# A change to a kernel

A Trainium2 kernel in Tile for eight cores. Each change is traced through the code before it is run; then its result is given, and at the end why.

## The inputs

From the reference program:

~~~python
kernel_name = 'mk_conv_preact_d2_conv_nhwc32_3b29c3'
_drawn_inputs = setup_float32
def setup_float32(seed: int = 0):
    np.random.seed(seed)
    _w = jnp.asarray
    def _rec_inputs():
        import jax
        import jax.numpy as jnp
        _gk = jax.random.key(0)
        x = -7.109e-05 + 0.9999 * jax.random.normal(jax.random.fold_in(_gk, 1), (8, 512, 512, 32), jnp.float32)
        return x
    x = _rec_inputs()
    def _L0_conv_setup():
        import jax, jax.numpy as jnp
        import numpy as np
        B, H, Wd, C = (8, 512, 512, 32)
        MODES = 32
        key = jax.random.key(0)
        k1, k2 = jax.random.split(key)
        x = jax.random.normal(k1, (B, H, Wd, C), dtype=jnp.float32)
        scale = (2.0 / (C + C)) ** 0.5
        W = jax.random.normal(k2, (MODES, MODES, C, C), dtype=jnp.float32) * scale
        return {'x': x, 'W': W}
    _L0_conv_all = _L0_conv_setup()
    _L0_conv_in = {k: v for k, v in _L0_conv_all.items() if k in ('W', )}
    del _L0_conv_all
    def _L1_conv_setup():
        import jax, jax.numpy as jnp
        import numpy as np
        from jax import lax
        K = 5
        PAD = K - 1
        PAD_L = PAD // 2
        PAD_R = PAD - PAD_L
        def _mvcnn_down(inputs, w, b):
            kernel = jnp.transpose(w[:, :, 0, :], (1, 0, 2))
            def conv_row(x):
                return lax.conv_general_dilated(x, kernel, window_strides=(1,), padding=[(PAD_L, PAD_R)], dimension_numbers=('NWC', 'WIO', 'NWC'))
            rows = jnp.transpose(inputs, (1, 0, 2, 3))
            def step(carry, row):
                x = row + carry
                r = jax.nn.relu(conv_row(x) + b)
                return (r, r)
            init = jnp.zeros_like(rows[0])
            _, out_rows = lax.scan(step, init, rows)
            return jnp.transpose(out_rows, (1, 0, 2, 3))
        key = jax.random.key(0)
        k1, k2 = jax.random.split(key)
        B, H, W, C = (16, 256, 256, 32)
        inputs = jax.random.normal(k1, (B, H, W, C), dtype=jnp.float32)
        w = jax.random.normal(k2, (C, K, 1, C), dtype=jnp.float32) * 0.05
        b = jnp.zeros((C,), dtype=jnp.float32)
        return {'inputs': inputs, 'w': w, 'b': b}
    _L1_conv_all = _L1_conv_setup()
    _L1_conv_in = {k: v for k, v in _L1_conv_all.items() if k in ('w', 'b', )}
    del _L1_conv_all
    return {
        "x": x,
        "L0_conv_W": _L0_conv_in["W"],
        "L1_conv_w": _L1_conv_in["w"],
        "L1_conv_b": _L1_conv_in["b"],
    }
def setup_float32(seed=0):
    import zlib
    import numpy as np
    out = dict(_drawn_inputs(seed))
    spreads = {'L1_conv_b': (0.0, 0.1)}
    factors = {}
    for name, (base, spread) in spreads.items():
        noise = np.random.default_rng([zlib.crc32(name.encode()), seed]).standard_normal(out[name].shape)
        drawn = base * np.exp(spread * noise) if base else spread * noise
        out[name] = jnp.asarray(drawn.astype(out[name].dtype))
    for name, factor in factors.items():
        out[name] = (out[name] * factor).astype(out[name].dtype)
    return out
def setup_inputs():
    return {k: jnp.asarray(v).astype(jnp.bfloat16) for k, v in setup_float32(0).items()}
~~~

## The kernel

This version passes the check below.

~~~python
import numpy as np
import ml_dtypes
from concourse import mybir
import concourse.bass as bass
from concourse.libnrt import logical_to_physical_core_id, get_dma_mask_from_physical
BF = mybir.dt.bfloat16
FP = mybir.dt.float32
ALU = mybir.AluOpType
ACTF = mybir.ActivationFunctionType
ET = mybir.EngineType
H = 512
N = 512 * 512
CR = 4
NCH = H // CR
RING = 4
SLOTS = 5
ND = 4
UR = 32
TB = 8
NPRE0, NPRE = 2, 8
DEPTH = 2
EPS = 1e-5
def input_shard_spec():
    return {
        "x": (("core_a", "core_b", "hbm"), None, None, None),
        "L0_conv_W": (("core_a", "core_b", "hbm"), None, None, None),
    }
def _consts():
    b16 = ml_dtypes.bfloat16
    k = np.arange(32)
    t = np.arange(512)
    ang = 2 * np.pi * ((t[:, None] * k[None, :]) % 512) / 512.0
    cos, sin = np.cos(ang), np.sin(ang)
    F = np.stack([cos, -sin], -1).reshape(4, 128, 64).transpose(1, 0, 2)
    Gre = np.stack([cos, -sin], -1)
    Gim = np.stack([sin, cos], -1)
    G = np.stack([Gre, Gim], 1).reshape(4, 128, 2, 64).transpose(1, 0, 2, 3)
    a = np.where(k == 0, 1.0, 2.0) / N
    Rt = np.concatenate([(cos * a).T, (sin * a).T], 0)
    Rt = Rt.reshape(64, 64, 2, 4).transpose(0, 2, 1, 3)
    E = np.stack([cos, -sin], -1).reshape(512, 64).T
    E2 = np.zeros((128, 2, 512))
    E2[:64, 0] = E
    E2[64:, 1] = E
    I = np.eye(128)
    c = np.arange(128) % 32
    D = (c[:, None] == c[None, :]).astype(float)
    A = (c[:, None] // 2 == c[None, :] // 2).astype(np.float32) / (2.0 * N)
    J = np.zeros((128, 64))
    J[2 * k + 1, 2 * k] = -1.0
    J[2 * k, 2 * k + 1] = 1.0
    JE = J[:64] @ E[:, :UR]
    JE = np.concatenate([JE, JE], 0)
    cb = lambda v: np.ascontiguousarray(v.reshape(v.shape[0], -1)).astype(b16)
    keep = np.concatenate([cb(E2), cb(I)], 1)
    return keep, np.concatenate([cb(F), cb(G), cb(D), cb(J), cb(JE)], 1), cb(Rt), A
def kernel(tc, ins, outs):
    nc = tc.nc
    x, W, cw, cbias = ins["x"], ins["L0_conv_W"], ins["L1_conv_w"], ins["L1_conv_b"]
    out = outs[0]
    PE, ACT, DVE, SP, g = nc.tensor, nc.scalar, nc.vector, nc.sync, nc.gpsimd
    ost = nc.alloc_sbuf_tensor("ost", [128, RING, 512], BF)
    rcv = [nc.alloc_sbuf_tensor(f"rcv{i}", [128, 7, 512], BF) for i in range(SLOTS)]
    ready = nc.alloc_semaphore("ready")
    sent = [nc.alloc_semaphore(f"sent{i}") for i in range(RING)]
    arrive = [nc.alloc_semaphore(f"arrive{i}") for i in range(SLOTS)]
    credit = [nc.alloc_semaphore(f"credit{i}") for i in range(SLOTS)]
    csent = nc.alloc_semaphore("csent")
    stored = nc.alloc_semaphore("stored")
    dsem = tc.alloc_semaphore("dsem", fresh=True)
    keep_np, big_np, rt_np, f32_np = _consts()
    keep_d = nc.inline_tensor(keep_np, "ckeep")
    big_d = nc.inline_tensor(big_np, "cbig")
    rt_d = nc.inline_tensor(rt_np, "crt")
    f32_d = nc.inline_tensor(f32_np, "cf32")
    import contextlib
    with contextlib.ExitStack() as st:
        cpool = st.enter_context(tc.sbuf_pool(name="const", bufs=1))
        xpool = st.enter_context(tc.sbuf_pool(name="x", bufs=1))
        keep = cpool.tile([128, keep_np.shape[1]], BF, name="keep")
        E2 = keep[:, 0:1024].rearrange("p (a b) -> p a b", a=2)
        I = keep[:, 1024:1152]
        ones_t = cpool.tile([128, 128], BF, name="ones")
        ones = ones_t[:]
        W3 = cpool.tile([128, 3, 128], BF, name="W3")
        kapD = cpool.tile([128, 128], BF, name="kapD")
        bb = cpool.tile([128, 1], BF, name="bb")
        bf = cpool.tile([128, 1], FP, name="bf")
        sm = [cpool.tile([128, 8], FP, name=f"sm{i}") for i in range(4)]
        sct = cpool.tile([128, 24], FP, name="sct")
        sc = [sct[:, i:i + 1] for i in range(24)]
        S2 = cpool.tile([128, 128], BF, name="S2")
        hib = cpool.tile([128, 1], BF, name="hib")
        uL = [cpool.tile([128, 76], BF, name=f"uL{i}") for i in range(2)]
        uR = [cpool.tile([128, 76], BF, name=f"uR{i}") for i in range(2)]
        epool = st.enter_context(tc.sbuf_pool(name="early", bufs=1))
        xbt = [epool.tile([128, 4096], BF, name="xb0")]
        rrp = st.enter_context(tc.sbuf_pool(name="rr", bufs=2))
        ptmp = tc.sbuf_pool(name="tmpc", bufs=1)
        flat = lambda t: t.rearrange("p a b -> p (a b)")
        wmine = flat(rcv[4][:, 0:2])
        Ysb = flat(rcv[4][0:64, 2:4])
        XB = flat(rcv[3][:, 0:4]).rearrange("p (a b c d) -> p a b c d", a=8, b=32, c=4)
        junk = rcv[3][:, 4]
        Yd = rcv[2][:, 4].rearrange("p (a b c) -> p a b c", a=8, b=32)
        Agg, diag, onesf = [rcv[2][:, i, 0:256].bitcast(FP) for i in range(3)]
        Z = flat(ost[:]).rearrange("p (r k c) -> p r k c", r=2, k=32)
        xt = {}
        xv = x[0].rearrange("(hc h) w c -> hc h (w c)", h=128)
        x0p = [xpool.tile([128, 8192], BF, name=f"x0p{i}") for i in range(2)]
        for wc in range(4):
            xt[0, wc] = x0p[wc // 2][:, (wc % 2) * 4096:(wc % 2) * 4096 + 4096]
            for hc in range(1, 4):
                xt[hc, wc] = xpool.tile([128, 4096], BF, name=f"x{hc}_{wc}")[:]
        tp_ = ptmp.__enter__()
        big = tp_.tile([128, 256], BF, name="big")[:]
        bg2 = flat(rcv[0][:, 0:2])[:, 0:big_np.shape[1] - 256]
        Rt = tp_.tile([64, 2, 64, 4], BF, name="Rt")
        F = big[:, 0:256].rearrange("p (a b) -> p a b", a=4)
        G = bg2[:, 0:512].rearrange("p (a r b) -> p a r b", a=4, r=2)
        D = bg2[:, 512:640]
        J = bg2[:, 640:704]
        JE = bg2[:, 704:704 + UR]
        wq = W3[:].rearrange("p a b -> p (a b)")[:, 0:160]
        M3 = rcv[0][:, 2, 0:384].rearrange("p (a b) -> p a b", a=3)
        short = [flat(rcv[3][:, 5:7]), flat(rcv[1][:, 0:2])]
        def load(wc, hc):
            SP.dma_start(out=xt[hc, wc], in_=xv[hc, :, wc * 4096:(wc + 1) * 4096])
        pW = tc.sbuf_pool(name="pW", bufs=1, side="right")
        Wsb = pW.__enter__().tile([128, 8, 1024], BF, name="Wsb")
        pa = tc.sbuf_pool(name="pa", bufs=1)
        pap = pa.__enter__()
        SP.dma_start(out=big, in_=big_d[:, 0:256])
        def loads(wc):
            for hc in range(4):
                load(wc, hc)
            if wc == 0:
                SP.dma_start(out=bg2, in_=big_d[:, 256:])
                SP.dma_start(out=keep[:], in_=keep_d[:, :])
            if wc == 3:
                SP.dma_start(out=Rt[:].rearrange("p a b c -> p (a b c)"), in_=rt_d[:, :])
        loads(0)
        st.enter_context(tc.manual_schedule(engines={ET.Pool}))
        for k in range(4):
            g.dma_start(out=wq[32 * k:32 * k + 32, :], in_=cw.rearrange("i k o c -> i (k o c)"))
            g.dma_start(out=bb[32 * k:32 * k + 32, :], in_=cbias.rearrange("(c o) -> c o", o=1))
        for k in range(4):
            g.dma_start(out=wmine[32 * k:32 * k + 32, :].rearrange("c (x d) -> c x d", d=32), in_=W[k].rearrange("x c d -> c x d"))
        g.dma_start(out=Agg, in_=f32_d[:, :])
        za = ACT.partition_id() >> 4
        zs = SP.partition_id() >> 4
        pid = SP.partition_id()
        st.enter_context(tc.manual_schedule(engines={ET.PE, ET.Activation, ET.DVE}))
        def grp(name, i):
            e = str(i.ins.engine)
            other = {"EngineType.Activation": "EngineType.DVE", "EngineType.DVE": "EngineType.Activation"}[e]
            tc.declare_no_dep(i.ins, group=name + other, reason="disjoint parts")
            tc.add_to_no_dep_group(name + e, i.ins)
        DVE.memset(ones, 1.0)
        for i in range(4):
            DVE.memset(sm[i][:], 0.0)
        for t in uL + uR:
            DVE.memset(t[:], 0.0)
        eps = sc[23]
        DVE.memset(eps, EPS)
        DVE.memset(flat(rcv[3][:, 0:4]), 0.0)
        def build_m3():
            DVE.memset(M3.rearrange("p a b -> p (a b)"), 0.0)
            DVE.tensor_copy(out=bf[:], in_=bb[:])
            for s in (-1, 0, 1):
                for ri in range(4):
                    for ro in range(4):
                        k = 4 * s + ri - ro + 2
                        if 0 <= k < 5:
                            DVE.tensor_copy(out=M3[32 * ri:32 * ri + 32, s + 1, 32 * ro:32 * ro + 32], in_=wq[32 * ri:32 * ri + 32, 32 * k:32 * k + 32])
        psX = tc.psum_pool(name="psX", bufs=1)
        ppx = psX.__enter__()
        X = ppx.tile([128, 8, 64], FP, name="X")
        SS = ppx.tile([128, 2], FP, name="st")
        psA = tc.psum_pool(name="psA", bufs=1)
        pp = psA.__enter__()
        state = {"ss": True, "x": True}
        def ssmm(s):
            for j in range(8):
                PE.matmul(SS[:, 0:1], lhsT=s[:, j * 128:(j + 1) * 128], rhs=ones[:, 0:1], start=state["ss"], stop=True, skip_group_check=True)
                state["ss"] = False
        uw = pap.tile([128, 1024], BF, name="sq", bufs=4)[:, 0:512]
        DVE.memset(uw, 0.0)
        wt = pp.tile([128, 16, UR], FP, name="xtp")
        for i in range(10):
            PE.matmul(wt[:].rearrange("p a b -> p (a b)"), lhsT=ones, rhs=uw, start=True, stop=True, skip_group_check=True)
        def stage2(wc, Z, mid=None):
            PE.matmul(SS[0:32, 1:2], lhsT=Z[:, 0, 0, :], rhs=ones[:, 0:1], start=False, stop=True, skip_group_check=True)
            for gg in range(8):
                if mid is not None and gg == 6:
                    mid()
                for ri in range(2):
                    PE.matmul(X[:, gg, :], lhsT=Z[:, ri, 4 * gg:4 * gg + 4, :].rearrange("p a b -> p (a b)"), rhs=G[:, wc, ri, :],
                              start=state["x"], stop=True, skip_group_check=True)
                    state["x"] = False
        nvar1, s1, is1, Nm = sc[2:6]
        V1, m1 = sct[:, 0:2], sc[1]
        st1 = None
        def norm1_stats():
            nonlocal st1
            DVE.tensor_copy(out=sm[0][:, 0:1], in_=SS[:, 0:1])
            DVE.tensor_copy(out=sm[0][0:32, 1:2], in_=SS[0:32, 1:2])
            st1 = ppx.tile([128, 2], FP, name="st")
            PE.matmul(st1[:], lhsT=Agg[:], rhs=sm[0][:, 0:2], start=True, stop=True)
        xb0 = xbt[0][:].rearrange("p (r q) -> p r q", q=128)
        def xtr(bk):
            t = pp.tile([128, 16, UR], FP, name="xtp")
            for i in range(16):
                q = 16 * bk + i
                PE.matmul(t[:, i], lhsT=xt[0, q // 32][:, (q % 32) * 128:(q % 32 + 1) * 128], rhs=I[:, 0:UR], start=(i == 0), stop=True, skip_group_check=True)
            return t
        def xte(bk, t):
            ACT.copy(xb0[:, :, 16 * bk:16 * bk + 16].rearrange("p r q -> p q r"), t[:])
        xtsteps = {(1, 1): 0, (1, 2): 1, (1, 3): 2, (2, 1): 3, (2, 2): 4, (2, 3): 5, (3, 1): 6, (3, 2): 7}
        pendz, pends = None, None
        for wc in range(4):
            zt = [pp.tile([128, 8, 64], FP, name="z", bufs=5) for _ in range(4)]
            for hc in range(4):
                def zmm(c0):
                    for c in range(c0, c0 + 8):
                        PE.matmul(zt[c // 8][:, c % 8, :], lhsT=xt[hc, wc][:, c::32], rhs=F[:, hc, :], start=(hc == 0 and c % 8 == 0), stop=True, skip_group_check=True)
                last = wc == 3 and hc == 3
                def sq(qt):
                    s = pap.tile([128, 1024], BF, name="sq", bufs=4)[:] if qt < 2 or last else short[qt - 2]
                    src = xt[hc, wc][:, qt * 1024:(qt + 1) * 1024]
                    if qt == 1 or (qt == 3 and not last):
                        ACT.activation(s, src, ACTF.Square)
                    else:
                        DVE.tensor_tensor(out=s, in0=src, in1=src, op=ALU.mult)
                    return s
                def add(a, b):
                    DVE.tensor_tensor(out=a, in0=a, in1=b, op=ALU.add)
                if wc == 2 and hc == 0:
                    build_m3()
                sqs = [sq(qt) for qt in range(4)]
                if not last:
                    add(sqs[0], sqs[2])
                    add(sqs[1], sqs[3])
                zmm(0)
                zmm(8)
                if hc == 0 and wc < 3:
                    loads(wc + 1)
                if pends:
                    ssmm(pends[0])
                zmm(16)
                if pends:
                    ssmm(pends[1])
                pends = sqs
                zmm(24)
                if (wc, hc) in xtsteps:
                    bk = xtsteps[wc, hc]
                    xte(bk, xtr(bk))
                if last:
                    def evac(b):
                        src = zt[b][:].rearrange("p c (k r) -> p r k c", r=2)
                        dst = Z[:, :, :, 8 * b:8 * b + 8]
                        if b < 3:
                            grp("Zw", ACT.copy(dst, src))
                        else:
                            grp("Zw", DVE.tensor_copy(out=dst, in_=src))
                    for b in range(4):
                        evac(b)
                    ssmm(sqs[0])
                    ssmm(sqs[1])
                    ssmm(sqs[2])
                    ssmm(sqs[3])
                    stage2(wc, Z, norm1_stats)
                else:
                    if pendz is not None and hc == 0:
                        stage2(*pendz)
                        pendz = None
                    if hc == 3:
                        for b in range(4):
                            src = zt[b][:].rearrange("p c (k r) -> p r k c", r=2)
                            dst = Z[:, :, :, 8 * b:8 * b + 8]
                            if b % 2 == 0:
                                ACT.copy(dst, src)
                            else:
                                DVE.tensor_copy(out=dst, in_=src)
                        pendz = (wc, Z)
        with tc.collective(replica_groups=[list(range(8))], shared_outs=[Wsb[:]], sems=1) as cc:
            (recv,) = cc.sems
            g.keepalive_nop([g.lower_ap(xt[3, 3])])
            cc.remote_dma_broadcast_einops(Wsb[:], wmine, remote_sem=recv, repeat="R p f -> S p R f")
            cc.wait_inc(recv, 16, acquire=[Wsb[:]])
        DVE.tensor_copy(out=V1, in_=st1[:])
        DVE.scalar_tensor_tensor(out=nvar1, in0=m1, scalar=m1, in1=V1[:, 0:1], op0=ALU.mult, op1=ALU.subtract)
        ACT.activation(is1, nvar1, ACTF.Sqrt, bias=eps, scale=-1.0)
        DVE.tensor_scalar(out=Nm, in0=m1, scalar1=float(N), scalar2=None, op0=ALU.mult)
        DVE.reciprocal(out=s1, in_=is1)
        psA.__exit__(None, None, None)
        psB = tc.psum_pool(name="psB", bufs=1)
        pp = psB.__enter__()
        def bank():
            return pp.tile([128, 512], FP, name="b", bufs=6)
        def warm(n):
            t = bank()
            for i in range(n):
                PE.matmul(t[:, 0:128], lhsT=ones, rhs=ones, start=True, stop=True, skip_group_check=True)
        warm(24)
        for hf in range(2):
            for j in range(4):
                q = slice(32 * j, 32 * j + 32)
                src = X[q, 4 * hf:4 * hf + 4].rearrange("p g (k r) -> p (g k) r", r=2)
                dst = XB[q, 4 * hf:4 * hf + 4, :, j, :].rearrange("p g k r -> p (g k) r")
                if j % 2 == 0:
                    grp("XBw", DVE.tensor_scalar(out=dst, in0=src, scalar1=s1[q], scalar2=None, op0=ALU.mult))
                else:
                    grp("XBw", ACT.activation(dst, src, ACTF.Copy, scale=s1[q]))
            if hf == 0:
                i_ = DVE.tensor_scalar(out=XB[0:32, 0, 0, 0, 0:1], in0=X[0:32, 0, 0:1], scalar1=Nm[0:32], scalar2=s1[0:32], op0=ALU.subtract, op1=ALU.mult)
                tc.add_to_no_dep_group("XBwEngineType.DVE", i_.ins)
        pa.__exit__(None, None, None)
        pd = tc.sbuf_pool(name="pd", bufs=1)
        pdp = pd.__enter__()
        P = [pdp.tile([64, 8, 64], BF, name=f"P{i}") for i in range(4)]
        U = pdp.tile([64, 32, UR], BF, name="U")
        DVE.memset(onesf, 1.0)
        def extract(t, dst, b, eng, j, gn):
            q = slice(32 * j, 32 * j + 32)
            s = t[q].rearrange("p (g k f e) -> p g k f e", g=2, k=8, f=4)[:, :, :, j, :]
            d = dst[q, :, 16 * b:16 * b + 16].rearrange("p k (g e) -> p g k e", e=8)
            if eng == "A":
                grp(gn, ACT.copy(d, s))
            else:
                grp(gn, DVE.tensor_copy(out=d, in_=s))
        Ydf = Yd.rearrange("p k y r -> p k (y r)")
        for b in range(4):
            t = bank()
            for i in range(2):
                for kg in range(8):
                    gg = 2 * b + i
                    PE.matmul(t[:, i * 256 + kg * 32:i * 256 + kg * 32 + 32], lhsT=Wsb[:, gg, kg * 128:(kg + 1) * 128],
                              rhs=XB[:, gg, 4 * kg:4 * kg + 4].rearrange("p a b c -> p (a b c)"), start=True, stop=True, skip_group_check=True)
            for j in range(4):
                extract(t, Ydf, b, "DADA"[j], j, "Ydw")
        pW.__exit__(None, None, None)
        pdT = tc.sbuf_pool(name="pT", bufs=1, side="right")
        pdTp = pdT.__enter__()
        T = [pdTp.tile([128, 32, 128], BF, name=f"T{i}") for i in range(2)]
        XDp = bank()
        xbv = XB.rearrange("p g (k f) y r -> p k f g (y r)", f=4)
        for j in range(4):
            PE.matmul(XDp[32 * j:32 * j + 32, :], lhsT=D[:, 32 * j:32 * j + 32], rhs=xbv[:, :, j], start=True, stop=True, skip_group_check=True)
        Yp = [bank(), bank()]
        for kg in range(8):
            PE.matmul(Yp[kg // 4][0:64, 128 * (kg % 4):128 * (kg % 4) + 128], lhsT=Yd[:, kg].rearrange("p y r -> p (y r)"), rhs=I, start=True, stop=True, skip_group_check=True)
        Yf = Ysb
        ACT.copy(Yf[:, 0:512], Yp[0][0:64])
        ACT.copy(Yf[:, 512:1024], Yp[1][0:64])
        y2 = Yd.rearrange("p k y r -> p (k y r)")
        xd2 = XDp[:]
        S = sm[1]
        DVE.scalar_tensor_tensor(out=S[0:32, 4:5], in0=y2[0:32, 0:1], scalar=0.5 / N, in1=y2[0:32, 0:1], op0=ALU.mult, op1=ALU.mult)
        DVE.scalar_tensor_tensor(out=S[0:32, 5:6], in0=y2[0:32, 1:2], scalar=-0.5 / N, in1=y2[0:32, 1:2], op0=ALU.mult, op1=ALU.mult)
        DVE.tensor_copy(out=S[0:32, 6:7], in_=y2[0:32, 0:1])
        DVE.scalar_tensor_tensor(out=junk, in0=y2, scalar=2.0 / N, in1=y2, op0=ALU.mult, op1=ALU.mult, accum_out=S[:, 2:3])
        DVE.scalar_tensor_tensor(out=junk[0:32, 0:64], in0=y2[0:32, 0:64], scalar=-1.5 / N, in1=y2[0:32, 0:64], op0=ALU.mult, op1=ALU.mult, accum_out=S[0:32, 3:4])
        DVE.scalar_tensor_tensor(out=junk, in0=xd2, scalar=4.0 / N, in1=y2, op0=ALU.mult, op1=ALU.mult, accum_out=S[:, 0:1])
        DVE.scalar_tensor_tensor(out=junk[0:32, 0:64], in0=xd2[0:32, 0:64], scalar=-2.0 / N, in1=y2[0:32, 0:64], op0=ALU.mult, op1=ALU.mult, accum_out=S[0:32, 1:2])
        warm(16)
        for b in range(2):
            t = bank()
            for i in range(16):
                d = 16 * b + i
                PE.matmul(t[0:32, UR * i:UR * i + UR], lhsT=Yf[:, d::32], rhs=E2[0:64, 0, 0:UR], start=True, stop=True, skip_group_check=True)
                PE.matmul(t[32:64, UR * i:UR * i + UR], lhsT=Yf[:, d::32], rhs=JE[0:64, :], start=True, stop=True, skip_group_check=True)
            ACT.copy(U[:, 16 * b:16 * b + 16].rearrange("p a b -> p (a b)"), t[0:64])
        st2 = ppx.tile([128, 8], FP, name="st")
        PE.matmul(st2[:, 0:7], lhsT=Agg, rhs=S[:, 0:7], start=True, stop=True)
        RtQ = Rt[:].rearrange("k s q r -> k r q s")
        def direct(c):
            cell = {}
            def mm(hh, r):
                if "t" not in cell:
                    cell["t"] = bank()
                PE.matmul(cell["t"][32 * r:32 * r + 32, 128 * hh:128 * hh + 128].rearrange("p (q s) -> p q s", s=2), lhsT=U[:, :, 4 * c + hh],
                          rhs=RtQ[:, r], start=True, stop=True, skip_group_check=True)
            def ev():
                xc = xbt[0][:, 512 * c:512 * c + 512]
                DVE.scalar_tensor_tensor(out=xc, in0=cell["t"][:], scalar=kap, in1=xc, op0=ALU.add, op1=ALU.add)
            return [lambda hh=hh, r=r: mm(hh, r) for hh in range(4) for r in range(4)], ev
        def pstage(b):
            t = bank()
            for i in range(8):
                d = 8 * b + i
                PE.matmul(t[0:32, 64 * i:64 * i + 64], lhsT=Yf[:, d::32], rhs=I[0:64, 0:64], start=True, stop=True, skip_group_check=True)
                PE.matmul(t[32:64, 64 * i:64 * i + 64], lhsT=Yf[:, d::32], rhs=J[0:64, :], start=True, stop=True, skip_group_check=True)
            ACT.copy(P[b][:].rearrange("p a b -> p (a b)"), t[0:64])
        def tstage(hf, b):
            cell = {}
            def mm(i, par):
                if "t" not in cell:
                    cell["t"] = bank()
                PE.matmul(cell["t"][64 * par:64 * par + 64, 128 * i:128 * i + 128], lhsT=P[b // 2][:, (4 * b + i) % 8, :],
                          rhs=Rt[:, par, 32 * hf:32 * hf + 32].rearrange("p a b -> p (a b)"), start=True, stop=True, skip_group_check=True)
            def ev():
                dst = T[hf][:].rearrange("p q (r d) -> p d (q r)", d=32)[:, 4 * b:4 * b + 4]
                ACT.copy(dst, cell["t"][:].rearrange("p (d e) -> p d e", d=4))
            return [lambda i=i, par=par: mm(i, par) for i in range(4) for par in range(2)] + [ev]
        V = sm[2]
        w1, w2, m2, var2, s2, is2, bs, nbs, kap = sc[6:15]
        X_ = mybir.AxisListType.X
        tq = [tstage(hf, b) for hf in range(2) for b in range(8)]
        d0, e0 = direct(0)
        d1, e1 = direct(1)
        DVE.tensor_reduce(out=V[:, 0:1], in_=st2[:, 0:2], axis=X_, op=ALU.add)
        DVE.tensor_reduce(out=V[:, 1:2], in_=st2[:, 2:6], axis=X_, op=ALU.add)
        DVE.tensor_copy(out=V[:, 2:3], in_=st2[:, 6:7])
        DVE.scalar_tensor_tensor(out=w1, in0=V[:, 0:1], scalar=is1, in1=nvar1, op0=ALU.mult, op1=ALU.subtract)
        DVE.scalar_tensor_tensor(out=w2, in0=V[:, 2:3], scalar=V[:, 2:3], in1=V[:, 1:2], op0=ALU.mult, op1=ALU.subtract)
        DVE.tensor_scalar(out=var2, in0=w1, scalar1=w2, scalar2=0.0, op0=ALU.subtract, op1=ALU.max)
        ACT.activation(is2, var2, ACTF.Sqrt, bias=eps)
        pstage(0)
        for f in d0:
            f()
        pstage(1)
        for f in tq[0] + tq[1]:
            f()
        DVE.tensor_tensor(out=m2, in0=m1, in1=V[:, 2:3], op=ALU.add)
        DVE.tensor_scalar(out=diag, in0=I, scalar1=is2, scalar2=None, op0=ALU.mult)
        inv = ppx.tile([128, 128], FP, name="st")
        PE.matmul(inv[:], lhsT=onesf, rhs=diag, start=True, stop=True)
        DVE.reciprocal(out=s2, in_=is2)
        DVE.scalar_tensor_tensor(out=kap, in0=bf[:], scalar=is2, in1=m2, op0=ALU.mult, op1=ALU.subtract)
        DVE.tensor_scalar(out=nbs, in0=bf[:], scalar1=is2, scalar2=-1.0, op0=ALU.mult, op1=ALU.mult)
        e0()
        DVE.tensor_tensor(out=bs, in0=bf[:], in1=is2, op=ALU.mult)
        xrow0 = xbt[0][:, 0:128]
        for t, q0, o in ((uL[0], 0, 1), (uR[0], 56, 2)):
            ACT.activation(t[:, o:o + 72], xrow0[:, q0:q0 + 72], ACTF.Identity, bias=nbs)
        DVE.scalar_tensor_tensor(out=W3[:], in0=M3, scalar=s2, in1=inv[:].unsqueeze(1).to_broadcast([128, 3, 128]), op0=ALU.mult, op1=ALU.mult)
        vv = sm[3]
        DVE.tensor_scalar(out=hib[:], in0=kap, scalar1=-1.0, scalar2=None, op0=ALU.mult)
        DVE.tensor_copy(out=vv[0:32, 0:1], in_=hib[0:32])
        DVE.scalar_tensor_tensor(out=vv[32:64, 0:1], in0=kap[32:64], scalar=-1.0, in1=hib[32:64], op0=ALU.mult, op1=ALU.subtract)
        DVE.tensor_scalar(out=kapD[:], in0=D, scalar1=vv[:, 0:1], scalar2=None, op0=ALU.mult)
        pstage(2)
        pstage(3)
        for f in d1:
            f()
        e1()
        DVE.tensor_scalar(out=S2[:], in0=I, scalar1=s2, scalar2=None, op0=ALU.mult)
        for b in range(NPRE0, NPRE):
            for f in tq[b]:
                f()
        def mask_for(s, d):
            m = get_dma_mask_from_physical(s, d)
            bits = [i for i in range(16) if m >> i & 1]
            k = (s * 4) % len(bits)
            return sum(1 << b for b in (bits + bits)[k:k + ND])
        with tc.tile_critical(name="comm", done={(dsem, 1): [ost[:]] + [t[:] for t in rcv]}) as section:
            g.sem_inc(dsem, 1)
            for arm in g.switch_core_id(n=128):
                rank = arm.logical % 8
                chip0 = arm.logical - rank
                def credit_out(slot):
                    for r in range(1, 8):
                        d = logical_to_physical_core_id(chip0 + r)
                        m = get_dma_mask_from_physical(arm.pa.phys, d)
                        g.remote_sem_update(remote_sem=credit[slot], local_sem=csent, pid=d % 8, routing_id=arm.pa.rid, dma_engine_mask=m & -m)
                if rank == 0:
                    for k in range(SLOTS):
                        credit_out(k)
                    for k in range(NCH - SLOTS):
                        g.wait_ge(stored, k + 1)
                        credit_out(k % SLOTS)
                    g.wait_ge(csent, NCH * 7)
                else:
                    d = logical_to_physical_core_id(chip0)
                    m = mask_for(arm.pa.phys, d)
                    for k in range(NCH):
                        g.wait_ge(ready, k + 1)
                        g.wait_ge(credit[k % SLOTS], k // SLOTS + 1)
                        g.remote_dma(rcv[k % SLOTS][:, rank - 1, :], ost[:, k % RING, :], remote_sem=arrive[k % SLOTS], local_sem=sent[k % RING],
                                     pid=d % 8, routing_id=arm.pa.rid, dma_engine_mask=m)
                    for i in range(RING):
                        g.wait_ge(sent[i], ((NCH - 1 - i) // RING + 1) * ND)
        rrs = {}
        prbank = None
        def xstore(row):
            if row < 128:
                return xbt[row // 32 % 2][:].rearrange("p (r q) -> p r q", q=128), row % 32
            return x0p[row // 64 % 2][:].rearrange("p (r q) -> p r q", q=128), row % 64
        def xchunk(k):
            t, r = xstore(4 * k)
            return t[:, r:r + 4].rearrange("p r q -> p (r q)")
        def xrow(h, q0, q1):
            t, r = xstore(h)
            return t[:, r, q0:q1]
        def produce(row0, nr):
            nw = 512 // nr
            hc, ho = row0 // 128, row0 % 128
            fs = []
            for q0 in range(0, 128, nw):
                cell = {}
                def mm(kind, i, q0=q0, cell=cell):
                    def f():
                        if "t" not in cell:
                            cell["t"] = bank()[:].rearrange("p (w h) -> p w h", w=nw)
                        q = q0 + i
                        if kind == 0:
                            PE.matmul(cell["t"][:, i], lhsT=xt[hc, q // 32][:, (q % 32) * 128:(q % 32 + 1) * 128],
                                      rhs=I[:, ho:ho + nr], start=(i == 0), stop=True, skip_group_check=True)
                        else:
                            PE.matmul(cell["t"][:, i], lhsT=T[q // 64][:, (q % 64) // 2, :], rhs=E2[:, q % 2, row0:row0 + nr], start=False, stop=True, skip_group_check=True)
                    return f
                def ev(q0=q0, cell=cell):
                    t, r = xstore(row0)
                    ACT.activation(t[:, r:r + nr, q0:q0 + nw].rearrange("p r q -> p q r"), cell["t"], ACTF.Identity, bias=kap)
                fs += [mm(0, i) for i in range(nw)] + [mm(1, i) for i in range(nw)] + [ev]
            return fs
        obs = {}
        def out_early(k):
            fs = []
            def kap_mm(a):
                if a == 0:
                    obs[k] = psC.tile([128, 4, 128], FP, name="ob", bufs=2)
                PE.matmul(obs[k][:, a], lhsT=ones, rhs=kapD[:], start=(a == 0), stop=True, skip_group_check=True)
            def x_mm(a):
                PE.matmul(obs[k][:, a], lhsT=xchunk(k)[:, a::4], rhs=I, start=False, stop=True, skip_group_check=True)
            for a in range(4):
                fs += [lambda a=a: kap_mm(a), lambda a=a: x_mm(a)]
            return fs
        def out_late(k):
            def r_mm(a):
                PE.matmul(obs[k][:, a], lhsT=rrs[k][:, a::4], rhs=S2[:], start=False, stop=True, skip_group_check=True)
            def ev():
                if k >= RING:
                    ACT.wait_ge(sent[k % RING], za + (k // RING) * ND)
                i_ = ACT.copy(ost[:, k % RING, :], obs[k][:].rearrange("p a b -> p (a b)"))
                tc.declare_no_dep(i_.ins, section, reason="slot semaphores order the ring")
                tc.add_to_no_dep_group("ostw", i_.ins)
                n_ = ACT.keepalive_nop([ACT.lower_ap(ost[:, k % RING, :])])
                tc.declare_no_dep(n_.ins, section, reason="slot semaphores order the ring")
                ACT.sem_inc(ready, 1)
            return [lambda a=a: r_mm(a) for a in range(4)] + [ev]
        units = [(r, 32) for r in range(32, 128, 32)] + [(r, 64) for r in range(128, 512, 64)]
        span = [(13, 30), (34, 62), (66, 94), (97, 126)] + [(r + (2 if r > 128 else 0), r + 62) for r in range(128, 448, 64)]
        psB.__exit__(None, None, None)
        psX.__exit__(None, None, None)
        psC = st.enter_context(tc.psum_pool(name="psC", bufs=1))
        bank = lambda: psC.tile([128, 512], FP, name="pr", bufs=2)
        first = []
        for b in range(NPRE, 16):
            first += tq[b]
            if (b - NPRE) % 2 == 1 and (b - NPRE) // 2 < 6:
                d_, e_ = direct(2 + (b - NPRE) // 2)
                first += d_ + [e_]
        work, earlyq, lateq, ui = first, [], [], 0
        wend = 11
        def pace(q, slots):
            m = -(-len(q) // max(1, slots))
            for f in q[:m]:
                f()
            del q[:m]
        def fill(part, h):
            hh = h % CR
            if lateq and h <= 2 * CR:
                pace(lateq, 2 - part)
            elif lateq and 2 * hh + part >= 3:
                pace(lateq, 2 * (2 - hh) + 2 - part)
            if earlyq:
                pace(earlyq, 2 * (3 - hh) + 2 - part)
            if work:
                pace(work, 2 * (wend - h) + 2 - part)
        for h in range(H):
            j, k, hh = h % TB, h // CR, h % CR
            n = 4 * (-(-(71 - j) // 4))
            cu, nx = h % 2, (h + 1) % 2
            if hh == 0:
                earlyq += out_early(k)
                psL = psC.tile([128, CR, 80], FP, name="psL", bufs=2)
                psR = psC.tile([128, CR, 80], FP, name="psR", bufs=2)
            if ui < len(units) and span[ui][0] == h:
                assert not work
                if ui == 0:
                    pd.__exit__(None, None, None)
                    ptmp.__exit__(None, None, None)
                    xbt.append(st.enter_context(tc.sbuf_pool(name="xb", bufs=1)).tile([128, 4096], BF, name="xb1"))
                work, wend = produce(*units[ui]), span[ui][1]
                ui += 1
            def step(dst, src, w0, w1):
                DVE.scalar_tensor_tensor(out=dst, in0=src, scalar=nbs, in1=xrow(h + 1, 4 * w0, 4 * w1), op0=ALU.max, op1=ALU.add)
            for s in range(3):
                PE.matmul(psL[:, hh, 8:8 + n], lhsT=W3[:, s], rhs=uL[cu][:, s:s + n], start=(s == 0), stop=(s == 2), skip_group_check=True)
            if h + 1 < H:
                step(uL[nx][:, 1:1 + n], psL[:, hh, 8:8 + n], 0, n // 4)
            fill(0, h)
            for s in range(3):
                PE.matmul(psR[:, hh, 72 - n:72], lhsT=W3[:, s], rhs=uR[cu][:, 73 - n + s:73 + s], start=(s == 0), stop=(s == 2), skip_group_check=True)
            if h + 1 < H:
                if j == TB - 1:
                    step(uL[nx][:, 65:73], psR[:, hh, 8:16], 16, 18)
                    step(uR[nx][:, 2:10], psL[:, hh, 64:72], 14, 16)
                step(uR[nx][:, 74 - n:74], psR[:, hh, 72 - n:72], 32 - n // 4, 32)
            if hh == CR - 1:
                rrs[k] = rrp.tile([128, 512], BF, name="rr")
                for half, src in ((0, psL), (1, psR)):
                    ACT.activation(rrs[k][:].rearrange("p (h q) -> p h q", h=4)[:, :, 64 * half:64 * half + 64], src[:, :, 8:72], ACTF.Relu, bias=bs)
            fill(1, h)
            if hh == CR - 1:
                assert not lateq and not earlyq
                lateq += out_late(k)
        for f in lateq:
            f()
        for case in tc.Switch({ET.SP: pid != 0}, 2):
            if case == 0:
                with tc.manual_schedule(engines={ET.SP}):
                    dmas = {}
                    def fin(k):
                        n = SP.keepalive_nop([SP.lower_ap(rcv[k % SLOTS][:])])
                        for d in dmas[k]:
                            tc.add_manual_dep(n.ins, d.ins.name, mybir.DependencyInfo(mybir.DependencyClass.Sync, mybir.DependencyReason.DATA), reason="stored")
                        SP.sem_inc(stored, 1)
                        SP.sem_inc(sent[k % RING], ND)
                    for k in range(NCH):
                        SP.wait_ge(ready, zs + (k + 1))
                        d0 = SP.dma_start(out=out[0, k * CR:k * CR + CR].flatten().rearrange("(p f) -> p f", p=128), in_=ost[:, k % RING, :])
                        tc.declare_no_dep(d0.ins, group="ostw", reason="slot semaphores order the ring")
                        SP.wait_ge(arrive[k % SLOTS], zs + (k // SLOTS + 1) * ND * 7)
                        d = SP.dma_start(out=out[1:8, k * CR:k * CR + CR].rearrange("b h w c -> b (h w c)").rearrange("b (p f) -> p b f", p=128), in_=rcv[k % SLOTS][:])
                        dmas[k] = (d0, d)
                        if k >= DEPTH:
                            fin(k - DEPTH)
                    for k in range(NCH - DEPTH, NCH):
                        fin(k)
        pdT.__exit__(None, None, None)
~~~

## The check

Each version is built for the chip and then run in the instruction-level simulator with its race detector on. The run must end, and the outputs must be finite and agree with the reference within bounds. A version can fail by a data race, a semaphore race, a deadlock, NaN or inf, wrong values, a read of memory that it has not written, or a refusal by the build. The simulator fills memory that was never written with NaN and refuses most reads of bytes that still belong to an earlier tile. Tile gives a tile its slot at its first write; tiles of one tag take their slots in the order in which the code first writes them, while other ready work may be reordered; a deadlock over slots is found when the kernel is built. The race detector takes semaphore waits and drains, with what follows from them, as order. Queue order serves between TensorE's matmuls and transposes, except in the row-tile case below; on another engine it does not order a compute instruction's write after an earlier compute instruction's read, whatever the distance. It also counts as data races, when nothing orders them, two engines on one PSUM bank and 32-partition quadrant, reads included; two matmuls from different row tiles of one tiling mode into one bank and quadrant; and two Pool instructions in which different Q7 cores both read or both write the same 16 partitions, the cores being counted from each operand's start partition. A wait on an engine's compute instruction covers its earlier compute instructions. Most reads of SBUF or PSUM bytes last written under another tensor's name are refused, padding included.

## Change 1, to the kernel above

~~~diff
--- before.py
+++ after.py
@@ -17,7 +17,6 @@
 ND = 4
 UR = 32
 TB = 8
-NPRE0, NPRE = 2, 8
 DEPTH = 2
 EPS = 1e-5
 def input_shard_spec():
@@ -302,6 +301,10 @@
             t = bank()
             for i in range(n):
                 PE.matmul(t[:, 0:128], lhsT=ones, rhs=ones, start=True, stop=True, skip_group_check=True)
+        def hot(n):
+            t = bank()
+            for i in range(n):
+                PE.matmul(t[:], lhsT=ones, rhs=keep[:, 0:512], start=True, stop=True, skip_group_check=True)
         warm(24)
         for hf in range(2):
             for j in range(4):
@@ -363,7 +366,7 @@
         DVE.scalar_tensor_tensor(out=junk[0:32, 0:64], in0=y2[0:32, 0:64], scalar=-1.5 / N, in1=y2[0:32, 0:64], op0=ALU.mult, op1=ALU.mult, accum_out=S[0:32, 3:4])
         DVE.scalar_tensor_tensor(out=junk, in0=xd2, scalar=4.0 / N, in1=y2, op0=ALU.mult, op1=ALU.mult, accum_out=S[:, 0:1])
         DVE.scalar_tensor_tensor(out=junk[0:32, 0:64], in0=xd2[0:32, 0:64], scalar=-2.0 / N, in1=y2[0:32, 0:64], op0=ALU.mult, op1=ALU.mult, accum_out=S[0:32, 1:2])
-        warm(16)
+        hot(4)
         for b in range(2):
             t = bank()
             for i in range(16):
@@ -374,24 +377,37 @@
         st2 = ppx.tile([128, 8], FP, name="st")
         PE.matmul(st2[:, 0:7], lhsT=Agg, rhs=S[:, 0:7], start=True, stop=True)
         RtQ = Rt[:].rearrange("k s q r -> k r q s")
-        def direct(c):
+        def direct(c, eng="D"):
             cell = {}
+            xc = xbt[0][:, 512 * c:512 * c + 512]
             def mm(hh, r):
                 if "t" not in cell:
                     cell["t"] = bank()
+                    if eng == "A":
+                        i_ = PE.matmul(cell["t"][:], lhsT=I, rhs=xc, start=True, stop=True, skip_group_check=True)
+                        for e in ("Activation", "DVE"):
+                            tc.declare_no_dep(i_.ins, group="xbwEngineType." + e, reason="disjoint parts")
                 PE.matmul(cell["t"][32 * r:32 * r + 32, 128 * hh:128 * hh + 128].rearrange("p (q s) -> p q s", s=2), lhsT=U[:, :, 4 * c + hh],
-                          rhs=RtQ[:, r], start=True, stop=True, skip_group_check=True)
+                          rhs=RtQ[:, r], start=(eng == "D"), stop=True, skip_group_check=True)
             def ev():
-                xc = xbt[0][:, 512 * c:512 * c + 512]
-                DVE.scalar_tensor_tensor(out=xc, in0=cell["t"][:], scalar=kap, in1=xc, op0=ALU.add, op1=ALU.add)
+                if eng == "A":
+                    grp("xbw", ACT.activation(xc, cell["t"][:], ACTF.Identity, bias=kap))
+                else:
+                    i_ = DVE.scalar_tensor_tensor(out=xc, in0=cell["t"][:], scalar=kap, in1=xc, op0=ALU.add, op1=ALU.add)
+                    if c < 4:
+                        grp("xbw", i_)
             return [lambda hh=hh, r=r: mm(hh, r) for hh in range(4) for r in range(4)], ev
         def pstage(b):
-            t = bank()
-            for i in range(8):
+            cell = {}
+            def mm(i, part):
+                if "t" not in cell:
+                    cell["t"] = bank()
                 d = 8 * b + i
-                PE.matmul(t[0:32, 64 * i:64 * i + 64], lhsT=Yf[:, d::32], rhs=I[0:64, 0:64], start=True, stop=True, skip_group_check=True)
-                PE.matmul(t[32:64, 64 * i:64 * i + 64], lhsT=Yf[:, d::32], rhs=J[0:64, :], start=True, stop=True, skip_group_check=True)
-            ACT.copy(P[b][:].rearrange("p a b -> p (a b)"), t[0:64])
+                PE.matmul(cell["t"][32 * part:32 * part + 32, 64 * i:64 * i + 64], lhsT=Yf[:, d::32], rhs=(I[0:64, 0:64], J[0:64, :])[part],
+                          start=True, stop=True, skip_group_check=True)
+            def ev():
+                ACT.copy(P[b][:].rearrange("p a b -> p (a b)"), cell["t"][0:64])
+            return [lambda i=i, part=part: mm(i, part) for i in range(8) for part in range(2)] + [ev]
         def tstage(hf, b):
             cell = {}
             def mm(i, par):
@@ -406,9 +422,12 @@
         V = sm[2]
         w1, w2, m2, var2, s2, is2, bs, nbs, kap = sc[6:15]
         X_ = mybir.AxisListType.X
-        tq = [tstage(hf, b) for hf in range(2) for b in range(8)]
-        d0, e0 = direct(0)
-        d1, e1 = direct(1)
+        dq = [direct(c, "DADADDDD"[c]) for c in range(8)]
+        def run(fs):
+            for f in fs:
+                f()
+        for c in range(4):
+            run(dq[c][0])
         DVE.tensor_reduce(out=V[:, 0:1], in_=st2[:, 0:2], axis=X_, op=ALU.add)
         DVE.tensor_reduce(out=V[:, 1:2], in_=st2[:, 2:6], axis=X_, op=ALU.add)
         DVE.tensor_copy(out=V[:, 2:3], in_=st2[:, 6:7])
@@ -416,12 +435,6 @@
         DVE.scalar_tensor_tensor(out=w2, in0=V[:, 2:3], scalar=V[:, 2:3], in1=V[:, 1:2], op0=ALU.mult, op1=ALU.subtract)
         DVE.tensor_scalar(out=var2, in0=w1, scalar1=w2, scalar2=0.0, op0=ALU.subtract, op1=ALU.max)
         ACT.activation(is2, var2, ACTF.Sqrt, bias=eps)
-        pstage(0)
-        for f in d0:
-            f()
-        pstage(1)
-        for f in tq[0] + tq[1]:
-            f()
         DVE.tensor_tensor(out=m2, in0=m1, in1=V[:, 2:3], op=ALU.add)
         DVE.tensor_scalar(out=diag, in0=I, scalar1=is2, scalar2=None, op0=ALU.mult)
         inv = ppx.tile([128, 128], FP, name="st")
@@ -429,7 +442,8 @@
         DVE.reciprocal(out=s2, in_=is2)
         DVE.scalar_tensor_tensor(out=kap, in0=bf[:], scalar=is2, in1=m2, op0=ALU.mult, op1=ALU.subtract)
         DVE.tensor_scalar(out=nbs, in0=bf[:], scalar1=is2, scalar2=-1.0, op0=ALU.mult, op1=ALU.mult)
-        e0()
+        dq[0][1]()
+        dq[1][1]()
         DVE.tensor_tensor(out=bs, in0=bf[:], in1=is2, op=ALU.mult)
         xrow0 = xbt[0][:, 0:128]
         for t, q0, o in ((uL[0], 0, 1), (uR[0], 56, 2)):
@@ -440,15 +454,10 @@
         DVE.tensor_copy(out=vv[0:32, 0:1], in_=hib[0:32])
         DVE.scalar_tensor_tensor(out=vv[32:64, 0:1], in0=kap[32:64], scalar=-1.0, in1=hib[32:64], op0=ALU.mult, op1=ALU.subtract)
         DVE.tensor_scalar(out=kapD[:], in0=D, scalar1=vv[:, 0:1], scalar2=None, op0=ALU.mult)
-        pstage(2)
-        pstage(3)
-        for f in d1:
-            f()
-        e1()
+        dq[2][1]()
+        dq[3][1]()
+        hot(4)
         DVE.tensor_scalar(out=S2[:], in0=I, scalar1=s2, scalar2=None, op0=ALU.mult)
-        for b in range(NPRE0, NPRE):
-            for f in tq[b]:
-                f()
         def mask_for(s, d):
             m = get_dma_mask_from_physical(s, d)
             bits = [i for i in range(16) if m >> i & 1]
@@ -541,19 +550,21 @@
                 ACT.sem_inc(ready, 1)
             return [lambda a=a: r_mm(a) for a in range(4)] + [ev]
         units = [(r, 32) for r in range(32, 128, 32)] + [(r, 64) for r in range(128, 512, 64)]
-        span = [(13, 30), (34, 62), (66, 94), (97, 126)] + [(r + (2 if r > 128 else 0), r + 62) for r in range(128, 448, 64)]
+        span = [(14, 30), (34, 62), (66, 94), (97, 126)] + [(r + (2 if r > 128 else 0), r + 62) for r in range(128, 448, 64)]
         psB.__exit__(None, None, None)
         psX.__exit__(None, None, None)
         psC = st.enter_context(tc.psum_pool(name="psC", bufs=1))
         bank = lambda: psC.tile([128, 512], FP, name="pr", bufs=2)
         first = []
-        for b in range(NPRE, 16):
-            first += tq[b]
-            if (b - NPRE) % 2 == 1 and (b - NPRE) // 2 < 6:
-                d_, e_ = direct(2 + (b - NPRE) // 2)
-                first += d_ + [e_]
+        for b in range(8):
+            if b % 2 == 0:
+                first += pstage(b // 2)
+            for hf in range(2):
+                first += tstage(hf, b)
+            if b % 2 == 0:
+                first += dq[4 + b // 2][0] + [dq[4 + b // 2][1]]
         work, earlyq, lateq, ui = first, [], [], 0
-        wend = 11
+        wend = 13
         def pace(q, slots):
             m = -(-len(q) // max(1, slots))
             for f in q[:m]:
@@ -561,6 +572,8 @@
             del q[:m]
         def fill(part, h):
             hh = h % CR
+            if h < 3:
+                hot(1)
             if lateq and h <= 2 * CR:
                 pace(lateq, 2 - part)
             elif lateq and 2 * hh + part >= 3:
~~~

### Trace

1. The diff, in order.
 - The constants `NPRE0, NPRE` go.
 - New `hot(n)`: one `bank()` tile, n matmuls of K=128 and 512 columns from `keep[:, 0:512]`.
 - `warm(16)` becomes `hot(4)` (tag "b", 6 banks).
 - `direct` gets `eng`. Form "A" opens its bank with `I @ xc`, accumulates, and evacuates on ACT; group "xbw" is new.
 - `pstage` becomes a list of 16 matmuls and one ACT copy. It reads `Yf` and `J` and writes `P[b]`.
 - `dq` replaces `d0/e0/d1/e1` and `tq`. Four directs run early, and the early `pstage` and `tstage` calls go.
 - `hot(4)` follows the evacuations.
 - `span[0]` goes from 13 to 14 and `wend` from 11 to 13.
 - `first` now holds all `pstage`, all `tstage`, and directs 4 to 7.
 - `fill` calls `hot(1)` for h < 3 (tag "pr", 2 banks).

2. Removed names. `NPRE0`, `NPRE`, `tq`, `d1` and `e0` appear in no remaining line. The SP block's `d0` is its own variable. Closed.

3. `hot`. `keep` is [128, 1024+128] in BF, and its DMA from `keep_d` sits in `loads(0)`, well before use. The output is 512 fp32 columns, exactly one bank. Each matmul has `start=True`, so nothing accumulates. Legal.

4. Form "A". Is accumulation right? `start=True` over [128, 512] clears and then sets every bit of the bank in all four quadrants. Then 16 matmuls with `start=False`, K=64, M=32, add at quadrant r, columns 128·hh to 128·hh+127. The Trainium skill's PSUM page says such a write adds where the bit is set, so the bank ends as x plus the direct term, and ACT adds `kap` as bias. That equals the old DVE sum. The K=128 opener and the K=64 matmuls start at row 0 in different tiling modes, so the rule on two row tiles of one mode is not met.

5. Is `xc` ordered without the declared dependence? The opener reads `xc` for c=1 and c=3. The ACT write of that `xc` reads the bank, so it waits for the last PE matmul there, which covers the earlier opener. The writes of c=0 and c=2 touch columns 0:512 and 1024:1536, apart from 512:1024 and 1536:2048. The `xte` copies that filled `xb0` are in no group, so the opener still depends on them. Later `step` reads are in no group either. Closed.

6. Banks in psB. Four directs hold four "b" tiles until their evacuations. XDp is released by DVE products issued before them, and Yp and the U tiles by ACT copies issued before them. `inv` uses "st" in `ppx`, and the DVE reads of `st2` precede it. `kap` needs no direct bank. No cycle.

7. Pacing. `first` has 4·17 + 16·9 + 4·17 = 280 entries. At h=0, part 0, the slots are 2·13+2 = 28, so m=10; next 270/27 = 10, and so on. The last ten go at h=13, part 1. At h=14 `assert not work` holds, and `pd` and `ptmp` close after P, U and Rt were last used. Direct 4 (rows 16 to 19) is evacuated at entry 51, in pace 5 (h=2), long before the `step` of h=15 reads row 16. Closed.

8. "pr" slots with `hot(1)`. Direct 4 is entries 35 to 51, and a `hot` comes before entries 40 and 50. So A is open, B takes the second slot, and B' needs a slot while A is still open. B has only its PE write, so its slot is free by then; slots come from a free pool, so B' takes B's. The order is that of PE alone, and no wait on A arises. No deadlock from the printed rule.

9. Order of producers. `pstage(b//2)` precedes `tstage(hf, b)` and `tstage(hf, b+1)`, which read `P[b//2]`. All of T is written by h=13, before `produce` at h=14. Closed.

10. Where do the moved `pstage` operands live? `Yf = Ysb` and `Ysb = flat(rcv[4][0:64, 2:4])`. `J = bg2[:, 640:704]` with `bg2 = flat(rcv[0][:, 0:2])...`, so J is `rcv[0][:, 1, 128:192]`. Both are scratch inside the receive buffers. Before the change all four `pstage` calls stood ahead of `with tc.tile_critical(name="comm", ...)`. Now they run from `fill`, after it. Does anything keep the receive buffers quiet that long?

11. The section. `done={(dsem, 1): [ost[:]] + [t[:] for t in rcv]}` lets later accesses of `rcv` go once `dsem` is 1, and `g.sem_inc(dsem, 1)` is the section's first line. So it holds back the PE reads only until the section begins. On rank 0 the section at once does `for k in range(SLOTS): credit_out(k)`, with no wait: all five slots are offered to the seven peers. The accesses it is ordered after are those written before it, which no longer include `pstage`.

12. The peers. Rank 2 waits for `ready` ≥ 1 and `credit[0]` ≥ 1, then writes `rcv[0][:, 1, :]` on rank 0, the 512 columns that contain J. `ready` reaches 1 after `out_late(0)`, queued at the end of h=3 and, since h ≤ 8, paced 2 - part: done by h=4. Ranks 3 and 4 write `rcv[4][:, 2, :]` and `rcv[4][:, 3, :]`, all of Yf, for chunk 4, near h=20 of their own loops.

13. The reads. Blocks of 70 entries: `pstage(0)` is 0-16 (h=0), `pstage(1)` 70-86 (h=3 to 4), `pstage(2)` 140-156 (h=7), `pstage(3)` 210-226 (h=10 to 11). So J is read on rank 0 at h=7 and h=10, after peers may send chunk 0 at h=4. Is there an order by another path? `credit_out(0)` precedes the first sends and does not wait for the PE reads of `pstage`. `arrive[0]` is waited on by SP only. Rank 0's `ready` is used by its own SP alone. Rank 2's row loop runs on its own data and its own `ready`. Nothing orders rank 2's write after rank 0's PE reads.

14. Could chunk 0's write merely be late? A race does not need it to be early, and the nominal gap is three to six rows. If it lands, `rhs=J[0:64, :]` holds output values of another image, so P[2] and P[3] rows 32 to 63, then T, then rows from 32 on would be wrong on rank 0. The Yf reads by `pstage(3)` against chunk 4 are unordered too, although further apart in time. D and JE are last read before the section, in `kapD` and the U loop.

15. Weighing. The arithmetic, banks, pacing and the new groups hold. The fault is that `pstage` reads `rcv[0]` and `rcv[4]` after the section has given away all five slots, with no semaphore between those PE reads and the peers' remote writes. It is unordered on every schedule. Wrong values on rank 0 would be its consequence and rank second. The forecast is a data race in SBUF.

Verdict before the run: it fails with a data race (chance of passing: 7 in 100).

### Result

The version failed with a data race.

~~~text
concourse.bass_interp.WorkerRaceCondition: Worker process crashed during simulation: 1 (exit code 1)
Worker 1 raised bass_rust.RaceCondition: Multi-core race on rcv0: prior op issued by core 0, current op issued by core 2 (detected on core 0)
WRITE(rcv0) without proper synchronization with prior op READ(rcv0) which is core 0 PE instruction #3087, but this WRITE is only synchronized with core 0 PE instructions through #2451.
Prior Instruction I-62074 :  PE Matmult out=[dt.float32@pr_62053_set+16832:[[512, 32], [1, 64]]] in=[dt.bfloat16@rcv0_set+640:[[3584, 64], [1, 64]], dt.bfloat16@rcv4_set+1055:[[3584, 64], [32, 32]]] start_tensor_calc=True stop_tensor_calc=True tile_size=(64, 32) tile_position=(0, 32) ldweights=False  update:S[PE_88]+=7 layer=timed_kernel
Current Instruction I-4730 :  PL RemoteDMAHostgenTriggerAnt wait:S[credit0]>=1 out=[dt.bfloat16@rcv0_set+512:[[3584, 128], [1, 512]]] in=[dt.bfloat16@ost_set:[[2048, 128], [1, 512]]] local_sem_update=SyncUpdate(sync_type='semaphore', id=102, ant_name='sent0', update_mode='sem-add-imm', update_value=4, update_reg=None) dma_engine_masks=[3840] alu_ops=[0] n_srcs=[1] n_dsts=[1] dst_core_ids=[4] dst_routing_ids=[0] dst_write_sems=[106] dst_write_sem_names=['arrive0'] src_core_ids=[256] src_read_sems=[256] src_read_sem_names=['']  layer=timed_kernel
Prior Instruction Traceback:
File "kernel.py", line 607, in kernel
fill(0, h)
File "kernel.py", line 584, in fill
pace(work, 2 * (wend - h) + 2 - part)
File "kernel.py", line 571, in pace
f()
File "kernel.py", line 410, in <lambda>
return [lambda i=i, part=part: mm(i, part) for i in range(8) for part in range(2)] + [ev]
File "kernel.py", line 406, in mm
PE.matmul(cell["t"][32 * part:32 * part + 32, 64 * i:64 * i + 64], lhsT=Yf[:, d::32], rhs=(I[0:64, 0:64], J[0:64, :])[part],
Fil
~~~

## Trying a fix

Steps 10 to 15 found it: core 0 PE #3087 reads J in rcv0 (`+640`) and Yf in rcv4 (`+1055`), unordered with core 2's RemoteDMA on credit0. The patch keeps both operands outside the receive slots, so Yf's unreported race goes too.

~~~diff
--- before.py
+++ after.py
@@ -325,4 +325,6 @@
         U = pdp.tile([64, 32, UR], BF, name="U")
         DVE.memset(onesf, 1.0)
+        DVE.tensor_copy(out=big[:, 0:64], in_=J)
+        J = big[:, 0:64]
         def extract(t, dst, b, eng, j, gn):
             q = slice(32 * j, 32 * j + 32)
@@ -354,5 +356,5 @@
         for kg in range(8):
             PE.matmul(Yp[kg // 4][0:64, 128 * (kg % 4):128 * (kg % 4) + 128], lhsT=Yd[:, kg].rearrange("p y r -> p (y r)"), rhs=I, start=True, stop=True, skip_group_check=True)
-        Yf = Ysb
+        Yf = pdp.tile([64, 1024], BF, name="Yf")[:]
         ACT.copy(Yf[:, 0:512], Yp[0][0:64])
         ACT.copy(Yf[:, 512:1024], Yp[1][0:64])
~~~

J is copied over the dead F columns of `big`, before the section, and Yf becomes a tile of `pd`; both pools close at h=14, after `pstage(3)`. No late PE read of a receive slot remains. `pd` grows from 6144 to 8192 bytes per partition, exactly what `pa` held there, so space should fit. The risk left is a fault in the new direct form or the longer pacing that the race hid. Chance of passing: 86 in 100.

The patched version passed the check.

The pass confirms that, with J in `big` and Yf in `pd`, no remote write races the moved `pstage` reads; it also shows that the space fits. The patch cures the fault, adds no wait on the row loop and keeps the whole change. It gives up 2048 bytes of `pd` and costs one DVE copy. No run tested either hunk alone, so the need for the Yf move rests on the code; the patched version was not run on a chip.

## Why change 1 failed

The rule is that a peer's write must be ordered after the last read of the bytes that it overwrites. Here the credit is the last signal from rank 0 that the write waits for, so the credit must follow that read. This comes from the code, where `credit_out` offers all five slots without a wait, and from the message. Before the change the section's own order protected these lines: it waits for the accesses of `rcv` written before it, and all `pstage` calls stood there.

On a chip this is harm, not only an objection of the checker: nothing holds the peers' writes until rank 0 has read J. The Trainium skill's architecture overview calls unsynchronised access to the same memory a real hazard. Which access lands first on a chip is not run.

The trace in hindsight. Steps 10 to 13 decided it. The recount gives 280 entries, ten per pace. Counted from zero, the last matmul of `pstage(3)`, which reads J, is entry 225, in pace 22, h=11 part 0, which fits `fill(0, h)`.

In step 14 "the nominal gap is three to six rows" should be three to seven: from h=4 to h=7 through h=11. The slip begins in step 13, where "J is read on rank 0 at h=7 and h=10" leaves out h=11, although its own blocks put the end of `pstage(3)` there. Step 12's "near h=20" for chunk 4 is loose: `out_late(4)` is queued at the end of h=19, but `fill` starts it at h=21 and its increment of `ready` comes at h=22.

Step 8 rested on how free slots are chosen, a guess about the builder. The patched version leaves those lines as they are, so its pass settles that doubt for the build.

To carry over. When a change moves work past the point where receive buffers are credited to peers, list every operand of that work that still lies in those buffers, constants included, and check that the peer's write is ordered after the last read of each, by the credit or by another wait.
